# A change to a kernel

A Trainium2 kernel in raw Bass. Each change is traced through the code before it is run; then its result is given, and at the end why.

## The inputs

From the reference program:

~~~python
kernel_name = 'mk_adj_resnorm_d2_adj_r2_2bbd15'
~~~

The reference program's inputs, by name, type and shape:

~~~text
x: float32 [16, 512, 256]
adj: int32 [16, 512, 512]
L0_gnn_attn_w: float32 [3, 512]
L0_gnn_attn_b: float32 [3]
L0_gnn_W1: float32 [3, 256, 1024]
L0_gnn_b1: float32 [3, 1024]
L0_gnn_W2: float32 [3, 1024, 256]
L0_gnn_b2: float32 [3, 256]
L0_gnn_g1: float32 [3, 256]
L0_gnn_beta1: float32 [3, 256]
L0_gnn_g2: float32 [3, 256]
L0_gnn_beta2: float32 [3, 256]
L1_gnn_W_proj: float32 [256, 256]
L1_gnn_W_att: float32 [8, 64]
L1_gnn_b_att: float32 [8]
~~~

## The kernel

This version passes the check below. Parts that the changes do not touch are left out, as marked.

~~~python
from collections import defaultdict
from contextlib import ExitStack
import concourse.bass as bass
from concourse import mybir
F32 = mybir.dt.float32
BF16 = mybir.dt.bfloat16
I32 = mybir.dt.int32
ALU = mybir.AluOpType
ACT = mybir.ActivationFunctionType
AX = mybir.AxisListType
P = 128
GRAPHS, N, D = 16, 512, 256
LAYERS, FF, HEADS, HD = 3, 1024, 8, 32
T = N // P
DT = D // P
FT = FF // P
PAIRS = GRAPHS // 2
SLOTS = 2 * LAYERS
EPS = 1e-5
SLOPE = 0.2
BIG = float(2 ** 100)
LEAST = -3.0e38
BANKS = 2
PARTS = 2
# ... lines 25 to 34 stand in the diff
CONSTS = 13
class Counts:
    def __init__(self):
        self.n = defaultdict(int)
    def skip(self, name, k=1):
        self.n[name] += k
# ... lines 41 to 43 left out
    def due(self, name, k=1):
        self.n[name] += k
        return self.n[name] > 0
    def now(self, name):
        return self.n[name]
def unit_of(u):
    return u // SLOTS, u % SLOTS % 2, u % SLOTS // 2
def made(g):
    p, k = g // SLOTS - 1, g % SLOTS
    table = MADE_AT_LAST if p == PAIRS - 2 else MADE_IN_SLOT
    first = 2 * HEADS * p + sum(table[:k])
    return list(range(first, first + table[k])) if p >= 0 else []
def turned(g):
    return made(g - 1) if g else []
# ... lines 58 to 63 stand in the diff
def first_ends(g):
    p, k = g // SLOTS, g % SLOTS
    return 2 * p if k == SLOTS - 1 else 2 * p - 1 if k == 0 and p else None
def build(nc, x, adj, attn_w, attn_b, w1, b1, w2, b2, g1, beta1, g2, beta2, w_proj, w_att, b_att, out,
          scr_n, scr_t):
    ctx = ExitStack()
    with ctx:
        def sb(name, shape, dt=F32):
            return ctx.enter_context(nc.sbuf_tensor(name, shape, dt))
        def pb(name, shape, dt=F32):
            return ctx.enter_context(nc.psum_tensor(name, shape, dt))
# ... lines 75 to 81 left out
        g1_row = sb("g1_row", [P, LAYERS, D])
        g2_row = sb("g2_row", [P, LAYERS, D])
        be2_row = sb("be2_row", [P, LAYERS, D])
# ... lines 85 to 92 stand in the diff
        xs = [sb(f"xs{s}", [P, T, D + 1]) for s in range(2)]
        mask0 = [sb(f"mask0_{s}", [P, T, N], BF16) for s in range(2)]
        mask1 = [sb(f"mask1_{s}", [P, T, N], BF16) for s in range(2)]
# ... lines 96 to 99 left out
        y_att = sb("y_att", [P, T, D])
# ... lines 101 to 104 left out
        prob0 = sb("prob0", [P, T, N])
        prob1 = [sb(f"prob1_{i}", [P, T, N]) for i in range(RING)]
        junk = prob0[:].rearrange("p t (a d) -> p t a d", a=2)
        raw0 = sb("raw0", [P, 2, T])
        col0 = sb("col0", [P, T])
# ... lines 110 to 115 stand in the diff
        up0, low0 = sb("up0", [P, T]), sb("low0", [P, T])
        up1, low1 = sb("up1", [P, RING, T]), sb("low1", [P, RING, T])
# ... lines 118 to 124 left out
        b2_in = prob1[1][:].rearrange("p t n -> p (t n)")[:, 0:LAYERS * D]
        watt_in = prob1[2][:].rearrange("p t n -> p (t n)")[:, 0:2 * D]
        prod = prob1[2][:, 2, 0:D]
# ... lines 128 to 136 stand in the diff
        av1_h = av1[:].rearrange("p (t i k) -> p t i k", t=T, i=SIDE)
        ff1 = [ffn[0], av0[0], av0[1], ffn[1]]
        def xT(graph):
# ... lines 140 to 147 stand in the diff
        s_colT, s_cols = sem("colT"), sem("cols")
        s_xin = [sem("xin0"), sem("xin1")]
# ... lines 150 to 155 stand in the diff
        s_ve, s_rstd, s_shift = sem("ve"), sem("rstd"), [sem("shift0"), sem("shift1")]
        s_hn, s_hT, s_hTe, s_ff1, s_gelu = sem("hn"), sem("hT"), sem("hTe"), sem("ff1"), sem("gelu")
        s_ff2, s_ff2e, s_hmul, s_x = sem("ff2"), sem("ff2e"), sem("hmul"), sem("x")
        s_x1T, s_x1Te, s_proj, s_xpe = sem("x1T"), sem("x1Te"), sem("proj"), sem("xpe")
        s_x1, s_ends, s_out = sem("x1"), sem("ends"), sem("out")
# ... lines 161 to 166 stand in the diff
            return xin[s] if l == 0 else xs[s]
        def rows(table, l):
            return table[:, l, :].unsqueeze(1).broadcast_to([P, T, D])
        def ring(q):
            return prob1[q % RING]
# ... lines 172 to 174 left out
        def _(sp):
            def load_x(graph):
                sp.dma_start(xin[graph % 2][:, :, 0:D], nodes(x, graph)).then_inc(s_xin[graph % 2], 16)
            def load_adj(graph):
                sp.dma_start(adj_sb[:], nodes(adj, graph)).then_inc(s_adj, 16)
            def load_x0(graph):
                sp.dma_start(x0r[:], nodes(x, graph)).then_inc(s_x0, 16)
            def bcast(dst, src):
                sp.dma_start(dst, src.partition_broadcast(P)).then_inc(s_const, 16)
            def column(dst, src):
                sp.dma_start(dst, src).then_inc(s_const, 16)
            def rows_in(src, at, n):
                column(col_rows[at:at + n, :], src.rearrange("l (t p) -> (l t) p", p=P))
            def store_out(graph):
                sp.wait_ge(s_out, graph + 1)
                sp.dma_start(nodes(out, graph), o1[:]).then_inc(s_outst, 16)
# ... lines 191 to 205 left out
            for l in range(LAYERS):
                sp.dma_start(w1_sb[:, l], w1[l].rearrange("(t p) f -> p t f", p=P)).then_inc(s_wts, 16)
                sp.dma_start(w2_sb[:, l], w2[l].rearrange("(t p) f -> p t f", p=P)).then_inc(s_wts, 16)
            load_x(1)
# ... lines 210 to 245 stand in the diff
                pool.wait_ge(s_ve, c("ve"))
                nc.gpsimd.tensor_tensor(rstd[which][:], veps[which][:], mhalf[:], ALU.pow).then_inc(s_rstd, 1)
                if which not in (ATTENDED, RESIDUAL):
                    c.skip("rstd")
                else:
                    pool.wait_ge(s_rstd, c("rstd"))
                    nc.gpsimd.tensor_tensor(shift[which][:], nmean[which][:], rstd[which][:], ALU.mult).then_inc(s_shift[which], 1)
            inverse_deviation(ATTENDED)
# ... lines 254 to 269 stand in the diff
            c = Counts()
            act.wait_ge(s_colT, 1)
            nc.scalar.copy(cols[:], ffn[0][:, 0:COLS]).then_inc(s_cols, 1)
            act.wait_ge(s_cols, 1)
            c.skip("arg", -LINES)
            def straight(q, t):
                if t == 0:
                    act.wait_ge(s_nm, c("nm"))
# ... lines 278 to 284 stand in the diff
                nc.scalar.activation(dst[:, t, :], pT[t % BANKS][:], ACT.Exp).then_inc(s_prob, 1)
            def transposed(dt, l):
                act.wait_ge(s_hT, c("hT"))
                nc.scalar.activation(hT[:, dt, :], av0[dt][:], ACT.Identity, bias=be1_col[:, l, dt:dt + 1],
                                     scale=g1_col[:, l, dt:dt + 1]).then_inc(s_hTe, 1)
            def gelu(l, f):
                act.wait_ge(s_ff1, c("ff1"))
                nc.scalar.activation(G[:, f, :], ff1[f % len(ff1)][:], ACT.Gelu,
                                     bias=b1_col[:, l, f:f + 1]).then_inc(s_gelu, 1)
            def head_rows(q):
                act.wait_ge(s_av1, c("av1"))
                nc.scalar.copy(rows_of(q), av1[0:AT + HD + 1, :]).then_inc(s_oT, 1)
            def normalise(which, src, dst, done):
                act.wait_ge(s_shift[which], c(f"shift{which}"))
                for t in range(T):
                    last = nc.scalar.activation(dst[:, t, 0:D], src[:, t, :], ACT.Identity, bias=shift[which][:, t:t + 1],
                                                scale=rstd[which][:, t:t + 1])
                last.then_inc(done, 1)
            def first_network_out(graph):
                if graph > 1:
                    act.wait_ge(s_ends, graph - 1)
                normalise(RESIDUAL, x0r, l1x[graph % 2], s_x1)
            def state_out(graph, dt):
                act.wait_ge(s_x1T, c("x1T"))
                nc.scalar.copy(xT(graph)[:, dt, :], av1[:]).then_inc(s_x1Te, 1)
            def values_out(graph, t):
                s = graph % 2
# ... lines 312 to 317 stand in the diff
                probabilities(None, t)
# ... lines 319 to 324 stand in the diff
                new, heads = made(g), turned(g)
                one, two, end = sides(heads)
                att = g + 1 < UNITS
                begin, ends = begun(g), first_ends(g)
                for f in range(FT):
                    if begin is not None:
                        if f < DT:
# ... lines 332 to 338 stand in the diff
                if heads:
                    probabilities(heads[0], 0)
                    probabilities(heads[0], 1)
# ... lines 342 to 352 left out
                if ends is not None and ends % 2 == 0:
                    first_network_out(ends)
                if not att:
                    for dt in range(DT):
# ... lines 357 to 364 stand in the diff
                for q in heads[1:2]:
                    for t in range(T):
# ... lines 367 to 375 left out
                for q in heads[2:3]:
                    probabilities(q, 1)
                if att:
# ... lines 379 to 385 stand in the diff
                    probabilities(q, 3)
# ... lines 387 to 421 stand in the diff
                for t in range(T):
                    last = v.bn_aggr(mv[:, t, :], stats[:, t, :])
                last.then_inc(s_dch, 1)
                dve.wait_ge(s_dch, c("dch"))
# ... lines 426 to 433 left out
            def make_masks(s):
# ... lines 435 to 437 left out
                v.tensor_scalar(mask0[s][:], adj_sb[:], 0.0, -BIG, ALU.is_le, ALU.mult).then_inc(s_dch, 1)
                dve.wait_ge(s_dch, c("dch"))
# ... lines 440 to 442 left out
                dve.wait_ge(s_dch, c("dch"))
# ... lines 444 to 447 left out
                last.then_inc(s_masks, 1)
                dve.wait_ge(s_masks, c("masks"))
                v.tensor_scalar(own[s][:], own[s][:], 0.0, -BIG, ALU.is_le, ALU.mult).then_inc(s_dch, 1)
                dve.wait_ge(s_dch, c("dch"))
            def keep_masks(s):
                v.tensor_copy(mask1[s][:], mask0[s][:]).then_inc(s_dch, 1)
                dve.wait_ge(s_dch, c("dch"))
# ... lines 455 to 458 left out
                dve.wait_ge(s_dch, c("dch"))
            def scores(s, l):
                if l == 0:
                    dve.wait_ge(s_xin[s], c(f"xin{s}", 16))
                for a in range(2):
                    for t in range(T):
                        last = v.tensor_tensor_reduce(out=junk[:, t, a, :], in0=state(s, l)[:, t, 0:D], in1=aw_row[:, l, a, :],
                                                      scale=1.0, scalar=0.0, op0=ALU.mult, op1=ALU.add,
                                                      accum_out=raw0[:, a, t:t + 1])
                last.then_inc(s_st, 1)
# ... lines 469 to 479 stand in the diff
                dve.wait_ge(s_dch, c("dch"))
                v.tensor_tensor(up, s, nm[:], ALU.add)
                v.scalar_tensor_tensor(low, s, SLOPE, nm[:], ALU.mult, ALU.add).then_inc(s_nm, 1)
                dve.wait_ge(s_nm, c("nm"))
            def first_targets(s):
# ... lines 485 to 504 stand in the diff
                    head_targets(q, t)
                head_maxima(q)
# ... lines 507 to 513 stand in the diff
                v.reciprocal(rec0[:, t:t + 1], bank[:, D:D + 1]).then_inc(s_dch, 1)
                dve.wait_ge(s_dch, c("dch"))
                v.scalar_tensor_tensor(y_att[:, t, :], bank[:, 0:D], rec0[:, t:t + 1], state(s, l)[:, t, 0:D], ALU.mult,
                                       ALU.add).then_inc(s_av0e, 1)
# ... lines 518 to 539 left out
            def times_gain(s, l):
                h = xs[s][:, :, 0:D]
                dve.wait_ge(s_hT, c("hT", DT))
                v.tensor_tensor(h, h, rows(g1_row, l), ALU.mult).then_inc(s_hmul, 1)
            def fed_forward(s, part):
# ... lines 545 to 549 left out
                v.tensor_tensor(y, ffn[part][:].rearrange("p (t d) -> p t d", d=D), y, ALU.add).then_inc(s_ff2e, 1)
            def layer_ends(s, l):
                dve.wait_ge(s_ff2e, c("ff2e", PARTS))
                statistics(FED, xs[s])
                for t in range(T):
                    last = v.scalar_tensor_tensor(xs[s][:, t, 0:D], xs[s][:, t, 0:D], mv[:, t, 0:1], g2_row[:, l, :],
                                                  ALU.subtract, ALU.mult)
                last.then_inc(s_dch, 1)
                dve.wait_ge(s_dch, c("dch"))
                dve.wait_ge(s_rstd, c("rstd"))
                for t in range(T):
                    last = v.scalar_tensor_tensor(xs[s][:, t, 0:D], xs[s][:, t, 0:D], rstd[FED][:, t:t + 1],
                                                  be2_row[:, l, :], ALU.mult, ALU.add)
                last.then_inc(s_x, 1)
                dve.wait_ge(s_x, c("x"))
            def first_network_ends(graph):
                dve.wait_ge(s_x0, 16 * (graph + 1))
                v.tensor_tensor(x0r[:], xs[graph % 2][:, :, 0:D], x0r[:], ALU.add).then_inc(s_dch, 1)
                dve.wait_ge(s_dch, c("dch"))
                statistics(RESIDUAL, x0r)
                c.skip("rstd")
# ... lines 571 to 576 stand in the diff
            def heads_out(q):
                h, graph = q % HEADS, q // HEADS
                dve.wait_ge(s_back, c("back"))
                v.reciprocal(rec[:], av1_h[:, :, :, HD]).then_inc(s_dch, 1)
                dve.wait_ge(s_dch, c("dch"))
                if h == 0 and graph:
                    dve.wait_ge(s_outst, 16 * graph)
                v.tensor_tensor(o1[:, :, h * HD:(h + SIDE) * HD].rearrange("p t (i k) -> p t i k", i=SIDE),
                                av1_h[:, :, :, 0:HD], rec[:].unsqueeze(3).broadcast_to([P, T, SIDE, HD]),
                                ALU.mult).then_inc(s_av1e, 1)
            def ends_with(q):
                return (q + SIDE) % HEADS == 0
            def graph_sum(graph):
                dve.wait_ge(s_av1e, (graph + 1) * HEADS // SIDE)
                v.scalar_tensor_tensor(o1[:], o1[:], 0.0, l1x[graph % 2][:], ALU.max, ALU.add).then_inc(s_ends, 1)
                dve.wait_ge(s_ends, graph + 1)
                statistics(LAST, o1)
            def graph_out():
                dve.wait_ge(s_rstd, c("rstd"))
                for t in range(T):
                    last = v.tensor_scalar(o1[:, t, :], o1[:, t, :], mv[:, t, 0:1], rstd[LAST][:, t:t + 1],
                                           ALU.subtract, ALU.mult)
                last.then_inc(s_out, 1)
            for b in xin + xs:
                v.memset(b[:, :, D:D + 1], 1.0)
# ... lines 602 to 608 stand in the diff
            products = prod.rearrange("p (h k) -> p h k", h=HEADS)
            for dt in range(DT):
                for a in range(2):
                    v.tensor_tensor(products, wp_sb[:, dt, 0:D].rearrange("p (h k) -> p h k", h=HEADS),
                                    watt[:, :, a, :], ALU.mult).then_inc(s_dch, 1)
                    dve.wait_ge(s_dch, c("dch"))
                    v.tensor_reduce(wp_sb[:, dt, D + a * HEADS:D + (a + 1) * HEADS], products, AX.X, ALU.add).then_inc(s_dch, 1)
                    dve.wait_ge(s_dch, c("dch"))
# ... lines 617 to 628 stand in the diff
            for t in range(T):
# ... lines 630 to 632 left out
            held = []
            for g in range(UNITS):
                (p, s, l), (_, s2, l2) = unit_of(g), unit_of(g + 1)
                k = g % SLOTS
                att = g + 1 < UNITS
                new = made(g)
                one, two, end = sides(turned(g))
                begin, ends = begun(g), first_ends(g)
# ... lines 641 to 645 left out
                if att:
# ... lines 647 to 665 stand in the diff
                    attention(s2, l2, *new[1:2])
                for i, q in enumerate(new[:-1]):
# ... lines 668 to 681 left out
                if k >= SLOTS - 2:
                    keep_masks(k - SLOTS + 2)
                    if p < PAIRS - 1:
# ... lines 685 to 722 stand in the diff
        @block.tensor
        def _(pe):
# ... lines 725 to 728 left out
            te = nc.tensor
            c.skip("prob", -BANKS)
            prob_at, arg_at = {}, {}
            at = T
            for g in range(UNITS):
# ... lines 734 to 740 stand in the diff
            spent, opened, turning = [0], [0], [0]
            def spread(row, col):
                for t in range(T):
                    last = te.transpose(row[:, t * P:(t + 1) * P], col[:, t:t + 1].broadcast_to([P, P]), ident[:])
                return last
            def first_target_row():
# ... lines 747 to 758 stand in the diff
                    pe.wait_ge(s_prob, c.now("prob"))
                for j in range(T):
                    last = te.transpose(pT[t % BANKS][:, j * P:(j + 1) * P], src[:, t, j * P:(j + 1) * P], ident[:])
                last.then_inc(s_pt, 1)
                prob_at[q, t] = c.n["prob"] + BANKS
            def attend(s, l, u, t):
# ... lines 765 to 767 left out
                if c.due("av0e"):
                    pe.wait_ge(s_av0e, c.now("av0e"))
                for j in range(T):
                    last = te.matmul(av0[t % BANKS][:, 0:D + 1], prob0[:, t, j * P:(j + 1) * P], state(s, l)[:, j, :],
                                     start=j == 0, stop=j == T - 1)
                last.then_inc(s_av0, 1)
# ... lines 774 to 780 stand in the diff
                    for i in range(SIDE):
                        last = te.matmul(av1[i * AT:i * AT + HD + 1, :], xp[q // HEADS % 2][:, j, q % HEADS + i, :],
# ... lines 783 to 797 left out
            def first_product(l, f):
                if f == 0:
                    pe.wait_ge(s_hTe, c("hTe", DT))
                if f in (0, len(ff1) - 1):
                    if c.due("ff2e"):
                        pe.wait_ge(s_ff2e, c.now("ff2e"))
# ... lines 804 to 809 left out
            def second_product(l, n):
                t, quarter = n // 4, n % 4
                if n in (0, 3):
# ... lines 813 to 819 stand in the diff
                if at + D == T // PARTS * D and quarter == 3:
                    last.then_inc(s_ff2, 1)
            def state_in(graph, dt):
                if dt == 0:
                    pe.wait_ge(s_x1, graph + 1)
                    if spent[0]:
                        pe.wait_ge(s_av1e, spent[0])
                else:
                    pe.wait_ge(s_x1Te, DT * graph + dt)
                turning[0] += 1
                for t in range(T):
                    last = te.transpose(av1[:, t * P:(t + 1) * P], l1x[graph % 2][:, t, dt * P:(dt + 1) * P], ident[:])
                last.then_inc(s_x1T, 1)
            def project(graph, t):
                if t == 0:
                    pe.wait_ge(s_x1Te, DT * graph + DT)
                    if spent[0]:
                        pe.wait_ge(s_av1e, spent[0])
                    opened[0] += 1
                else:
                    pe.wait_ge(s_xpe, T * graph + t)
                for dt in range(DT):
# ... lines 842 to 847 stand in the diff
                between(0)
                turn(unit, 1, prob0)
# ... lines 850 to 861 stand in the diff
            attention(0, 0, 0, lambda i: None)
            for dt in range(DT):
# ... lines 864 to 866 left out
            pe.wait_ge(s_wts, 16 * 2 * LAYERS)
            for g in range(UNITS):
                (_, s, l), (_, s2, l2) = unit_of(g), unit_of(g + 1)
                new, heads = made(g), turned(g)
                one, two, end = sides(heads)
# ... lines 872 to 881 stand in the diff
                        second_product(l, 4 + dt)
                    for t in range(T):
# ... lines 884 to 895 stand in the diff
                for t in range(T):
                    for q in heads[:1]:
                        if t == 2:
                            second_product(l, t)
# ... lines 900 to 907 stand in the diff
                    last_graph_begins()
                if one is not None:
                    attend_heads(one)
                for t in range(T):
                    for q in heads[1:2]:
                        turn(q, t, ring(q))
                    if att or t >= DT:
# ... lines 915 to 924 stand in the diff
                    second_product(l, 10 + t)
                    if t == 0 and two is not None:
                        attend_heads(two)
                    if t == 1 and att:
                        for dt in range(DT):
# ... lines 930 to 961 stand in the diff
_INS = ["x", "adj", "L0_gnn_attn_w", "L0_gnn_attn_b", "L0_gnn_W1", "L0_gnn_b1", "L0_gnn_W2", "L0_gnn_b2",
# ... lines 963 to 979 left out
~~~

## The check

Each version is built for the chip and then run in the instruction-level simulator with its race detector on. The run must end, and the outputs must be finite and agree with the reference within bounds. A version can fail by a data race, a semaphore race, a deadlock, NaN or inf, wrong values, a read of memory that it has not written, or a refusal by the build. The simulator fills memory that was never written with NaN and refuses most reads of bytes that still belong to an earlier tile. The race detector takes semaphore waits and drains, with what follows from them, as order. Queue order serves between TensorE's matmuls and transposes, except in the row-tile case below; on another engine it does not order a compute instruction's write after an earlier compute instruction's read, whatever the distance. It also counts as data races, when nothing orders them, two engines on one PSUM bank and 32-partition quadrant, reads included; two matmuls from different row tiles of one tiling mode into one bank and quadrant; and two Pool instructions in which different Q7 cores both read or both write the same 16 partitions, the cores being counted from each operand's start partition. A wait on an engine's compute instruction covers its earlier compute instructions. Most reads of SBUF or PSUM bytes last written under another tensor's name are refused, padding included.

## Change 1, to the kernel above

~~~diff
--- before.py
+++ after.py
@@ -25,10 +25,11 @@
 SIDE = 2
 AT = P // SIDE
 RING = 6
-LINES = 4
+LINES = 3
+ROWS = 2
 UNITS = PAIRS * SLOTS
 MADE_IN_SLOT = [3, 3, 3, 3, 2, 2]
-MADE_AT_LAST = [3, 3, 3, 4, 3, 0]
+MADE_AT_LAST = [3, 3, 3, 3, 3, 1]
 LAST_HEADS = (PAIRS - 1) * 2 * HEADS
 ATTENDED, RESIDUAL, FED, LAST = range(4)
 COLS = LAYERS * (2 * DT + FT)
@@ -58,6 +59,9 @@
 def sides(heads):
     ends = [h - 1 if h % SIDE else None for h in heads] + 4 * [None]
     return ends[0], ends[1], ends[2] if ends[2] is not None else ends[3]
+def ended(g):
+    spent = [two for two in sides(turned(g - 1)) if two is not None and (two + SIDE) % HEADS == 0] if g else []
+    return spent[0] // HEADS if spent else None
 def begun(g):
     p, k = g // SLOTS - 1, g % SLOTS
     return None if p < 0 else {0: 2 * p, 2: 2 * p + 1}.get(k)
@@ -85,8 +89,8 @@
         aw_row = sb("aw_row", [P, LAYERS, 2, D])
         ab_row = sb("ab_row", [P, LAYERS])
         ba_row = sb("ba_row", [P, HEADS])
-        bias = sb("bias", [P, LAYERS, D], BF16)
-        ones_b = sb("ones_b", [P, P], BF16)
+        bias = sb("bias", [P, D], BF16)
+        select = sb("select", [P, LAYERS], BF16)
         ident = sb("ident", [P, P])
         mhalf = sb("mhalf", [P, T])
         xin = [sb(f"xin{s}", [P, T, D + 1]) for s in range(2)]
@@ -110,6 +114,7 @@
         raw1 = [sb(f"raw1_{s}", [P, T, 2 * HEADS]) for s in range(2)]
         s1 = [sb(f"s1_{s}", [P, T, HEADS]) for s in range(2)]
         line = sb("line", [P, LINES, N])
+        trow1 = sb("trow1", [P, ROWS, N])
         mx = sb("mx", [P, T])
         zneg = sb("zneg", [P, T])
         nm = sb("nm", [P, T])
@@ -128,9 +133,8 @@
         col_rows = prob1[3][0:COLS, 0, 0:P]
         piece = [prob1[4][:].rearrange("p t n -> p (t n)")[:, i * LAYERS * D // 2:(i + 1) * LAYERS * D // 2].bitcast(BF16)
                  for i in range(3)]
-        bias_flat = bias[:].rearrange("p l d -> p (l d)")
         ffn = [pb(f"ffn{i}", [P, N]) for i in range(BANKS)]
-        trow = pb("trow", [P, N])
+        trow0 = pb("trow", [P, N])
         pT = [pb(f"pT{i}", [P, N]) for i in range(BANKS)]
         av0 = [pb(f"av0_{i}", [P, N]) for i in range(BANKS)]
         av1 = pb("av1", [P, N])
@@ -140,8 +144,14 @@
             h = graph * HEADS
             if graph == GRAPHS - 1:
                 return hT
-            free = h - 1 if graph % 2 else h + 1 if graph == GRAPHS - 2 else h + 3
-            return ring(free)[:, 0:DT, :]
+            return ring(room(graph))[:, 0:DT, :]
+        def targets_of(graph):
+            if graph == GRAPHS - 1:
+                return y_att[0:HEADS, 0:DT, :].rearrange("p t n -> p (t n)")
+            return ring(room(graph))[0:HEADS, DT, :]
+        def room(graph):
+            h = graph * HEADS
+            return h - 1 if graph % 2 else h + 1 if graph == GRAPHS - 2 else h + 3
         def sem(name):
             return ctx.enter_context(nc.semaphore(name))
         s_const, s_wts, s_setup, s_init, s_idn = sem("const"), sem("wts"), sem("setup"), sem("init"), sem("idn")
@@ -150,6 +160,8 @@
         s_x0, s_adj, s_outst = sem("x0"), sem("adj"), sem("outst")
         s_masks = sem("masks")
         s_st, s_trow, s_mt, s_nm = sem("st"), sem("trow"), sem("mt"), sem("nm")
+        s_rowsT, s_rows, s_rowst, s_mt1 = sem("rowsT"), sem("rows"), sem("rowst"), sem("mt1")
+        s_trow1 = [sem(f"trow1_{i}") for i in range(ROWS)]
         s_line, s_arg, s_pt, s_prob = sem("line"), sem("arg"), sem("pt"), sem("prob")
         s_av0, s_av0e = sem("av0"), sem("av0e")
         s_av1, s_oT, s_back, s_av1e = sem("av1"), sem("oT"), sem("back"), sem("av1e")
@@ -161,6 +173,7 @@
         s_dch = sem("dch")
         s_passed = sem("passed")
         block = ctx.enter_context(nc.Block())
+        rows_dram = nc.dram_tensor("rows_dram", (GRAPHS, HEADS, N), F32, kind="Internal").ap()
         def nodes(dram, graph):
             return dram.rearrange("g (t p) d -> g p t d", p=P)[graph]
         def state(s, l):
@@ -210,36 +223,68 @@
             sp.wait_ge(s_masks, 1)
             load_adj(1)
             load_x0(0)
-            for p in range(PAIRS):
+            def store_rows(graph):
+                sp.wait_ge(s_rows, graph + 1)
+                sp.dma_start(rows_dram[graph], targets_of(graph)).then_inc(s_rowst, 16)
+                sp.wait_ge(s_rowst, 16 * (graph + 1))
+            def load_row(q):
+                if q >= ROWS:
+                    sp.wait_ge(s_mt1, q - ROWS + 1)
+                sp.dma_start(trow1[:, q % ROWS, :],
+                             rows_dram[q // HEADS, q % HEADS].partition_broadcast(P)).then_inc(s_trow1[q % ROWS], 16)
+            def load_rows(heads):
+                for q in heads:
+                    if (q + ROWS) // HEADS == q // HEADS:
+                        load_row(q + ROWS)
+            def first_rows(graph):
+                store_rows(graph)
+                for q in range(graph * HEADS, graph * HEADS + ROWS):
+                    load_row(q)
+            for g in range(UNITS):
+                p, k = g // SLOTS, g % SLOTS
                 last = p == PAIRS - 1
-                if not last:
+                new = made(g)
+                if k == 0 and not last:
                     sp.wait_ge(s_masks, 2 * p + 2)
                     load_adj(2 * p + 2)
                     sp.wait_ge(s_av0e, (SLOTS * p + 1) * T)
                     load_x(2 * p + 2)
+                if begun(g) is not None and begun(g) % 2 == 0:
+                    first_rows(begun(g))
+                load_rows(new[:1])
+                if ended(g) is not None:
+                    store_out(ended(g))
+                if begun(g) is not None and begun(g) % 2:
+                    first_rows(begun(g))
+                load_rows(new[1:2])
+                if k == 0 and not last:
                     sp.wait_ge(s_av0e, (SLOTS * p + 2) * T)
                     load_x(2 * p + 3)
-                if p > 1:
-                    store_out(2 * p - 3)
-                if p:
+                if k == SLOTS - 2 and not last:
+                    sp.wait_ge(s_masks, 2 * p + 3)
+                    load_adj(2 * p + 3)
+                load_rows(new[2:])
+                if k == 1 and p:
                     sp.wait_ge(s_x1, 2 * p)
                     load_x0(2 * p)
-                    store_out(2 * p - 2)
-                if not last:
-                    sp.wait_ge(s_masks, 2 * p + 3)
-                    load_adj(2 * p + 3)
-                sp.wait_ge(s_x1, 2 * p + 1)
-                load_x0(2 * p + 1)
-            for graph in range(GRAPHS - 3, GRAPHS):
-                store_out(graph)
+                if k == SLOTS - 1:
+                    sp.wait_ge(s_x1, 2 * p + 1)
+                    load_x0(2 * p + 1)
+            first_rows(GRAPHS - 2)
+            load_rows(range(LAST_HEADS, LAST_HEADS + 3))
+            store_out(GRAPHS - 3)
+            load_rows(range(LAST_HEADS + 3, LAST_HEADS + HEADS))
+            first_rows(GRAPHS - 1)
+            load_rows(range(LAST_HEADS + HEADS, GRAPHS * HEADS))
+            store_out(GRAPHS - 2)
+            store_out(GRAPHS - 1)
             sp.wait_ge(s_outst, 16 * GRAPHS)
         @block.gpsimd
         def _(pool):
             c = Counts()
             nc.gpsimd.memset(ident[:], 0.0).then_inc(s_idn, 1)
-            nc.gpsimd.memset(ones_b[:], 1.0).then_inc(s_idn, 1)
             nc.gpsimd.memset(mhalf[:], -0.5).then_inc(s_idn, 1)
-            pool.wait_ge(s_idn, 3)
+            pool.wait_ge(s_idn, 2)
             nc.gpsimd.affine_select(out=ident[:], in_=ident[:], compare_op=ALU.not_equal, fill=1.0, base=0,
                                     pattern=[[-1, P]], channel_multiplier=1).then_inc(s_idn, 1)
             def inverse_deviation(which):
@@ -254,16 +299,17 @@
             for g in range(UNITS):
                 if g:
                     inverse_deviation(FED)
-                if first_ends(g) is not None:
+                if g + 1 == UNITS:
+                    inverse_deviation(RESIDUAL)
+                if ended(g) is not None:
+                    inverse_deviation(LAST)
+                if first_ends(g) is not None and g + 1 < UNITS:
                     inverse_deviation(RESIDUAL)
                 if g + 1 < UNITS:
                     inverse_deviation(ATTENDED)
-                for two in sides(turned(g)):
-                    if two is not None and (two + SIDE) % HEADS == 0:
-                        inverse_deviation(LAST)
             inverse_deviation(FED)
             inverse_deviation(RESIDUAL)
-            for graph in range(GRAPHS - 2, GRAPHS):
+            for graph in range(GRAPHS - 3, GRAPHS):
                 inverse_deviation(LAST)
         @block.scalar
         def _(act):
@@ -278,7 +324,8 @@
                 if c.due("arg"):
                     act.wait_ge(s_arg, c.now("arg"))
                 src, low = (prob0, low0[:, t:t + 1]) if q is None else (ring(q), low1[:, q % RING, t:t + 1])
-                nc.scalar.activation(line[:, t % LINES, :], src[:, t, :], ACT.Identity, bias=low, scale=SLOPE).then_inc(s_line, 1)
+                c.skip("straight")
+                nc.scalar.activation(line[:, c.now("straight") % LINES, :], src[:, t, :], ACT.Identity, bias=low, scale=SLOPE).then_inc(s_line, 1)
             def probabilities(q, t):
                 act.wait_ge(s_pt, c("pt"))
                 dst = prob0 if q is None else ring(q)
@@ -312,6 +359,9 @@
                 act.wait_ge(s_proj, c("proj"))
                 nc.scalar.copy(xp[s][:, t, :, 0:HD], av1[:, 0:D].rearrange("p (h k) -> p h k", h=HEADS))
                 nc.scalar.copy(raw1[s][:, t, :], av1[:, D:D + 2 * HEADS]).then_inc(s_xpe, 1)
+            def targets_out(graph):
+                act.wait_ge(s_rowsT, graph + 1)
+                nc.scalar.copy(targets_of(graph), av1[0:HEADS, :]).then_inc(s_rows, 1)
             for t in range(T):
                 straight(None, t)
             for t in range(T):
@@ -319,6 +369,7 @@
             normalise(ATTENDED, y_att, xs[0], s_hn)
             for dt in range(DT):
                 transposed(dt, 0)
+            held = []
             for g in range(UNITS):
                 p, s, l = unit_of(g)
                 _, s2, l2 = unit_of(g + 1)
@@ -332,7 +383,11 @@
                             state_out(begin, f)
                         elif f < DT + T:
                             values_out(begin, f - DT)
+                        elif f == DT + T:
+                            targets_out(begin)
                     gelu(l, f)
+                for q in held:
+                    straight(q, T - 1)
                 if att:
                     straight(None, 0)
                     straight(None, 1)
@@ -357,8 +412,9 @@
                         state_out(GRAPHS - 2, dt)
                     for t in range(T):
                         values_out(GRAPHS - 2, t)
+                    targets_out(GRAPHS - 2)
                 for q in new[:1]:
-                    for t in range(T):
+                    for t in range(T - (q == new[-1])):
                         straight(q, t)
                 if one is not None and not att:
                     head_rows(one)
@@ -379,7 +435,7 @@
                     for dt in range(DT):
                         transposed(dt, l2)
                 for q in new[1:2]:
-                    for t in range(T):
+                    for t in range(T - (q == new[-1])):
                         straight(q, t)
                 for q in heads[2:3]:
                     probabilities(q, 2)
@@ -387,35 +443,38 @@
                 for q in heads[3:]:
                     for t in range(T):
                         probabilities(q, t)
-                if not att:
-                    for t in range(T):
-                        straight(LAST_HEADS, t)
                 for q in new[2:]:
-                    for t in range(T):
+                    for t in range(T - (q == new[-1])):
                         straight(q, t)
                 if end is not None:
                     head_rows(end)
-                if ends is not None and ends % 2:
-                    first_network_out(ends)
-            for h in range(LAST_HEADS, GRAPHS * HEADS):
+                held = new[-1:]
+                if g and first_ends(g - 1) is not None and first_ends(g - 1) % 2:
+                    first_network_out(first_ends(g - 1))
+            for q in held:
+                straight(q, T - 1)
+            for h in range(LAST_HEADS - 1, GRAPHS * HEADS):
                 n = h - LAST_HEADS
-                if n == 2:
-                    first_network_out(GRAPHS - 1)
                 for t in range(T):
                     if h + 1 < GRAPHS * HEADS:
                         straight(h + 1, t)
                     probabilities(h, t)
-                    if n == 3 and t % 2:
-                        state_out(GRAPHS - 1, t // 2)
-                    if n == 5:
+                    if n == 2 and t < DT:
+                        state_out(GRAPHS - 1, t)
+                    if n == 3:
                         values_out(GRAPHS - 1, t)
-                    if n and h % SIDE == 0 and t == 1:
+                    if h % SIDE == 0 and t == (1 if n != 2 else 2):
                         head_rows(h - SIDE)
+                if n == 1:
+                    first_network_out(GRAPHS - 1)
+                if n == 3:
+                    targets_out(GRAPHS - 1)
             head_rows(GRAPHS * HEADS - SIDE)
         @block.vector
         def _(dve):
             c = Counts()
             v = nc.vector
+            at = [0]
             def aggregate(which):
                 dve.wait_ge(s_dch, c("dch"))
                 dve.sem_inc(s_passed, 1)
@@ -469,11 +528,10 @@
                 dve.wait_ge(s_st, c("st"))
                 v.tensor_scalar(col0[:], raw0[:, 0, :], ab_row[:, l:l + 1], None, ALU.add).then_inc(s_dch, 1)
                 dve.wait_ge(s_dch, c("dch"))
-            def masked_targets(out_, mask, t):
-                return v.tensor_tensor_reduce(out=out_[:, t, :], in0=trow[:], in1=mask[:, t, :], scale=1.0, scalar=LEAST,
+            def masked_targets(out_, targets, mask, t):
+                return v.tensor_tensor_reduce(out=out_[:, t, :], in0=targets, in1=mask[:, t, :], scale=1.0, scalar=LEAST,
                                               op0=ALU.add, op1=ALU.max, accum_out=mx[:, t:t + 1])
             def maxima(s, up, low):
-                dve.wait_ge(s_mt, c("mt"))
                 v.scalar_tensor_tensor(zneg[:], mx[:], -1.0, s, ALU.mult, ALU.subtract).then_inc(s_dch, 1)
                 dve.wait_ge(s_dch, c("dch"))
                 v.scalar_tensor_tensor(nm[:], zneg[:], SLOPE, zneg[:], ALU.mult, ALU.min).then_inc(s_dch, 1)
@@ -485,20 +543,22 @@
                 dve.wait_ge(s_trow, c("trow"))
                 dve.sem_inc(s_passed, 1)
                 for t in range(T):
-                    last = masked_targets(prob0, mask0[s], t)
+                    last = masked_targets(prob0, trow0[:], mask0[s], t)
                 last.then_inc(s_mt, 1)
+                dve.wait_ge(s_mt, c("mt"))
                 maxima(col0[:], up0[:], low0[:])
             def head_targets(q, t):
                 if t == 0:
-                    dve.wait_ge(s_trow, c("trow"))
+                    dve.wait_ge(s_trow1[q % ROWS], 16 * (q // ROWS + 1))
                     if q >= RING:
                         before = q - RING
                         dve.wait_ge(s_back if before % SIDE else s_av1, before // SIDE + 1)
                     dve.sem_inc(s_passed, 1)
-                last = masked_targets(ring(q), mask1[q // HEADS % 2], t)
+                last = masked_targets(ring(q), trow1[:, q % ROWS, :], mask1[q // HEADS % 2], t)
                 if t == T - 1:
-                    last.then_inc(s_mt, 1)
+                    last.then_inc(s_mt1, 1)
             def head_maxima(q):
+                dve.wait_ge(s_mt1, q + 1)
                 maxima(s1[q // HEADS % 2][:, :, q % HEADS], up1[:, q % RING, :], low1[:, q % RING, :])
             def head_line(q):
                 for t in range(T):
@@ -507,7 +567,8 @@
             def exponents(q, t):
                 dve.wait_ge(s_line, c("line"))
                 m, up = (prob0[:, t, :], up0[:, t:t + 1]) if q is None else (ring(q)[:, t, :], up1[:, q % RING, t:t + 1])
-                v.scalar_tensor_tensor(m, m, up, line[:, t % LINES, :], ALU.add, ALU.max).then_inc(s_arg, 1)
+                at[0] += 1
+                v.scalar_tensor_tensor(m, m, up, line[:, at[0] % LINES, :], ALU.add, ALU.max).then_inc(s_arg, 1)
             def attended(s, l, t):
                 bank = av0[t % BANKS]
                 dve.wait_ge(s_av0, c("av0"))
@@ -571,6 +632,7 @@
             def graph_begins(graph):
                 s = graph % 2
                 dve.wait_ge(s_xpe, T * (graph + 1))
+                dve.wait_ge(s_rowst, 16 * (graph + 1))
                 v.tensor_tensor(s1[s][:], raw1[s][:, :, 0:HEADS], ba_row[:].unsqueeze(1).broadcast_to([P, T, HEADS]),
                                 ALU.add).then_inc(s_dch, 1)
                 dve.wait_ge(s_dch, c("dch"))
@@ -602,7 +664,7 @@
             for b in xp:
                 v.memset(b[:, :, :, HD:HD + 1], 1.0)
             v.memset(bias[:], 0.0).then_inc(s_init, 1)
-            dve.wait_ge(s_idn, 4)
+            dve.wait_ge(s_idn, 3)
             make_masks(0)
             dve.wait_ge(s_const, 16 * CONSTS)
             watt = watt_in.rearrange("p (h a k) -> p h a k", h=HEADS, a=2)
@@ -617,12 +679,18 @@
             v.tensor_tensor(be1_in, be1_in, b2_in, ALU.add).then_inc(s_dch, 1)
             dve.wait_ge(s_dch, c("dch"))
             dve.wait_ge(s_init, 1)
+            for l in range(LAYERS):
+                last = v.tensor_reduce(select[:, l:l + 1], ident[:, 3 * l:3 * l + 3], AX.X, ALU.max)
+            last.then_inc(s_dch, 1)
+            dve.wait_ge(s_dch, c("dch"))
             for i in range(3):
                 v.tensor_copy(piece[i], be1_in).then_inc(s_dch, 1)
                 dve.wait_ge(s_dch, c("dch"))
                 v.tensor_tensor(be1_in, be1_in, piece[i], ALU.subtract)
-                v.scalar_tensor_tensor(bias_flat, piece[i], ident[:, i:i + 1], bias_flat, ALU.mult, ALU.add).then_inc(s_dch, 1)
-                dve.wait_ge(s_dch, c("dch"))
+                for l in range(LAYERS):
+                    v.scalar_tensor_tensor(bias[:], piece[i][:, l * D:(l + 1) * D], ident[:, 3 * l + i:3 * l + i + 1], bias[:],
+                                           ALU.mult, ALU.add).then_inc(s_dch, 1)
+                    dve.wait_ge(s_dch, c("dch"))
             dve.sem_inc(s_setup, 1)
             scores(0, 0)
             first_targets(0)
@@ -647,19 +715,28 @@
                     first_targets(s2)
                 else:
                     first_network_ends(ends)
+                done = ended(g)
+                if done is not None:
+                    graph_sum(done)
                 for q in held:
                     for t in range(T):
                         exponents(q, t)
+                if done is not None:
+                    graph_out()
                 held = new[-1:]
-                if begin is not None:
-                    graph_begins(begin)
-                for t in range(T):
-                    for q in new[:1]:
+                soon = new[:1] if begin is None or begin % 2 else []
+                for t in range(T):
+                    for q in soon:
                         head_targets(q, t)
                     if att:
                         exponents(None, t)
+                for q in soon:
+                    head_maxima(q)
+                if begin is not None:
+                    graph_begins(begin)
                 for q in new[:1]:
-                    head_maxima(q)
+                    if not soon:
+                        head_line(q)
                 if att:
                     if ends is not None:
                         first_network_ends(ends)
@@ -685,38 +762,33 @@
                         make_masks(k - SLOTS + 2)
                 if two is not None:
                     heads_out(two)
-                    if ends_with(two):
-                        graph_sum(two // HEADS)
-                        graph_out()
                 if not att:
                     graph_begins(GRAPHS - 2)
                     head_line(LAST_HEADS)
-                    head_line(LAST_HEADS + 1)
                 fed_forward(s, 1)
                 if end is not None:
                     heads_out(end)
-                    if ends_with(end):
-                        graph_sum(end // HEADS)
-                        graph_out()
-            for h in range(LAST_HEADS, GRAPHS * HEADS):
+            for h in range(LAST_HEADS - 1, GRAPHS * HEADS):
                 n = h - LAST_HEADS
+                done = h % SIDE and ends_with(h - 1 - SIDE)
                 for t in range(T):
                     exponents(h, t)
                     if h + 2 < GRAPHS * HEADS:
                         head_targets(h + 2, t)
-                    if t == 1 and n > SIDE and h % SIDE:
+                    if t == 1 and n > 0 and h % SIDE:
                         heads_out(h - 1 - SIDE)
+                        if done:
+                            graph_sum((h - 1 - SIDE) // HEADS)
                 if h + 2 < GRAPHS * HEADS:
                     head_maxima(h + 2)
+                if n > 0 and done:
+                    graph_out()
+                if n == -1:
+                    layer_ends(1, LAYERS - 1)
                 if n == 0:
-                    layer_ends(1, LAYERS - 1)
-                if n == 1:
                     first_network_ends(GRAPHS - 1)
-                if n == 5:
+                if n == 4:
                     graph_begins(GRAPHS - 1)
-                if n > SIDE and h % SIDE and ends_with(h - 1 - SIDE):
-                    graph_sum(GRAPHS - 2)
-                    graph_out()
             heads_out(GRAPHS * HEADS - SIDE)
             graph_sum(GRAPHS - 1)
             graph_out()
@@ -734,7 +806,7 @@
                 for unit in made(g - 1)[-1:] + [("x", g + 1)] * (g + 1 < UNITS) + made(g)[:-1]:
                     arg_at[unit] = at
                     at += T
-            for q in range(LAST_HEADS, GRAPHS * HEADS):
+            for q in range(LAST_HEADS - 1, GRAPHS * HEADS):
                 arg_at[q] = at
                 at += T
             arg_at["x", 0] = 0
@@ -747,12 +819,7 @@
                 pe.wait_ge(s_st, c("st"))
                 if c.due("mt"):
                     pe.wait_ge(s_mt, c.now("mt"))
-                spread(trow, raw0[:, 1, :]).then_inc(s_trow, 1)
-            def target_row(q):
-                pe.wait_ge(s_xpe, T * (q // HEADS + 1))
-                if c.due("mt"):
-                    pe.wait_ge(s_mt, c.now("mt"))
-                spread(trow, raw1[q // HEADS % 2][:, :, HEADS + q % HEADS]).then_inc(s_trow, 1)
+                spread(trow0, raw0[:, 1, :]).then_inc(s_trow, 1)
             def turn(q, t, src):
                 pe.wait_ge(s_arg, arg_at[q] + t + 1)
                 if c.due("prob"):
@@ -774,7 +841,7 @@
             def attend_heads(q):
                 pe.wait_ge(s_prob, prob_at[q + 1, T - 1])
                 pe.wait_ge(s_x1Te, turning[0])
-                pe.wait_ge(s_xpe, T * opened[0])
+                pe.wait_ge(s_rows, opened[0])
                 if spent[0]:
                     pe.wait_ge(s_av1e, spent[0])
                 for j in range(T):
@@ -813,7 +880,7 @@
                     pe.wait_ge(s_gelu, c("gelu", 2))
                 part, at = t // (T // PARTS), t % (T // PARTS) * D
                 if quarter == 0:
-                    te.matmul(ffn[part][:, at:at + D], ones_b[:], bias[:, l, :], start=True, stop=False)
+                    te.matmul(ffn[part][:, at:at + D], select[:, l:l + 1].broadcast_to([P, P]), bias[:], start=True, stop=False)
                 for f in range(quarter * FT // 4, (quarter + 1) * FT // 4):
                     last = te.matmul(ffn[part][:, at:at + D], G[:, f, t * P:(t + 1) * P], w2_sb[:, l, f, :],
                                      start=False, stop=f == FT - 1)
@@ -842,6 +909,11 @@
                     last = te.matmul(av1[:, 0:D + 2 * HEADS], xT(graph)[:, dt, t * P:(t + 1) * P], wp_sb[:, dt, :],
                                      start=dt == 0, stop=dt == DT - 1)
                 last.then_inc(s_proj, 1)
+            def targets_in(graph):
+                pe.wait_ge(s_xpe, T * (graph + 1))
+                for t in range(T):
+                    last = te.transpose(av1[0:HEADS, t * P:(t + 1) * P], raw1[graph % 2][:, t, HEADS:2 * HEADS], ident[:])
+                last.then_inc(s_rowsT, 1)
             def attention(s, l, u, between):
                 unit = ("x", u)
                 turn(unit, 0, prob0)
@@ -850,12 +922,11 @@
                 attend(s, l, u, 0)
                 turn(unit, 2, prob0)
                 attend(s, l, u, 1)
-                between(1)
                 turn(unit, 3, prob0)
                 attend(s, l, u, 2)
-                between(2)
+                between(1)
                 attend(s, l, u, 3)
-            pe.wait_ge(s_idn, 4)
+            pe.wait_ge(s_idn, 3)
             pe.wait_ge(s_const, 16 * CONSTS)
             te.transpose(ffn[0][:, 0:COLS], col_rows, ident[0:COLS, 0:COLS]).then_inc(s_colT, 1)
             first_target_row()
@@ -872,10 +943,7 @@
                 att = g + 1 < UNITS
                 begin = begun(g)
                 def between(i):
-                    if i != 1:
-                        second_product(l, 4 + i // 2)
-                    elif len(new) > 1:
-                        target_row(new[1])
+                    second_product(l, 4 + i)
                 def last_graph_begins():
                     for dt in range(DT):
                         state_in(GRAPHS - 2, dt)
@@ -884,12 +952,15 @@
                         project(GRAPHS - 2, t)
                         if t < DT:
                             second_product(l, 6 + t)
+                    targets_in(GRAPHS - 2)
                 for f in range(FT):
                     if begin is not None:
                         if f < DT:
                             state_in(begin, f)
                         elif f < DT + T:
                             project(begin, f - DT)
+                        elif f == DT + T:
+                            targets_in(begin)
                     if f == FT - 3 and att:
                         first_target_row()
                     first_product(l, f)
@@ -900,8 +971,6 @@
                         turn(q, t, ring(q))
                     if t != 2 or not heads:
                         second_product(l, t)
-                    if t == 0 and new:
-                        target_row(new[0])
                 if att:
                     attention(s2, l2, g + 1, between)
                 else:
@@ -915,10 +984,6 @@
                         second_product(l, 6 + t)
                 if one is not None:
                     heads_back(one)
-                if len(new) > 2:
-                    target_row(new[2])
-                if not att:
-                    target_row(LAST_HEADS)
                 for t in range(T):
                     for q in heads[2:3]:
                         turn(q, t, ring(q))
@@ -930,32 +995,28 @@
                             transpose_state(s2, dt)
                     if t == 1 and two is not None:
                         heads_back(two)
-                if len(new) > 3:
-                    target_row(new[3])
                 for q in heads[3:]:
                     for t in range(T):
                         turn(q, t, ring(q))
-                if not att:
-                    target_row(LAST_HEADS + 1)
                 second_product(l, 14)
                 if end is not None:
                     attend_heads(end)
                 second_product(l, 15)
                 if end is not None:
                     heads_back(end)
-            for h in range(LAST_HEADS, GRAPHS * HEADS):
+            for h in range(LAST_HEADS - 1, GRAPHS * HEADS):
                 n = h - LAST_HEADS
-                if h + 2 < GRAPHS * HEADS:
-                    target_row(h + 2)
                 for t in range(T):
                     turn(h, t, ring(h))
-                    if n == 3 and t % 2:
-                        state_in(GRAPHS - 1, t // 2)
-                    if n == 5:
+                    if n == 2 and t < DT:
+                        state_in(GRAPHS - 1, t)
+                    if n == 3:
                         project(GRAPHS - 1, t)
-                    if n and h % SIDE == 0 and t == 1:
+                    if h % SIDE == 0 and t == (1 if n != 2 else 2):
                         attend_heads(h - SIDE)
-                if n and h % SIDE == 0:
+                if n == 3:
+                    targets_in(GRAPHS - 1)
+                if h % SIDE == 0:
                     heads_back(h - SIDE)
             attend_heads(GRAPHS * HEADS - SIDE)
             heads_back(GRAPHS * HEADS - SIDE)
~~~

### Trace

1. Hunks in order.
- Constants: LINES 4→3, ROWS=2, MADE_AT_LAST becomes [3,3,3,3,3,1]; `ended(g)` is added.
- SBUF/PSUM: `bias` [P,D] bf16, `select` [P,3] bf16, no `ones_b`, new `trow1` [P,2,512], `trow` renamed `trow0`.
- `targets_of`/`room`: ring row DT, or `y_att` for graph 15. New semaphores rowsT, rows, rowst, mt1, trow1_0/1, and DRAM `rows_dram`.
- SP: loop per unit, with row stores, row loads and moved output stores.
- Pool: s_idn total 3; LAST moved.
- ACT: `targets_out`, line index by count, held last tile, tail from head 111.
- DVE: heads read `trow1`; `graph_sum`/`graph_out` moved; bias built in rows 3l+i.
- PE: `target_row` gone, `targets_in` added, bias matmul uses `select`, tail from 111.

2. Bias. `select[:, l]` is the max over `ident[:, 3l:3l+3]`: one on rows 3l..3l+2. `bias` rows 3l+i get piece i of layer l, each add followed by a dch wait, after the memset (`s_init`, 1). The product sums three pieces into every output row, as intended. `ident` is finished by s_idn 3 (memset, memset, select), awaited by DVE and PE. The arithmetic closes.

3. Space: `trow1` adds 4096 bytes per partition; `line` gives back 2048, `bias` 1024, `ones_b` 256. Growth is under 1 KiB.

4. Line slots. ACT's count starts at 1 and so does `at[0]`; the orders are held t=3, x, new heads without the last tile, against DVE's held 0..3, x, new[:-1]. They agree, three tiles ahead. `c.due("arg")` starts at -3. For made(47)=[111], ACT issues tiles 0..2 in the unit and tile 3 after the loop; DVE reads them in the tail at h=111. This holds.

5. Is the targets row free where ACT writes it? At k=0 an even graph uses ring(h+3), the slot of head h-3. Heads h-4,h-3 were attended in the previous unit, and `state_in` waits av1e. Head h+3 is written after `graph_begins`, which waits `s_rowst`. At k=2 an odd graph uses ring(h-1), written again by head h-1 in `attention` after `graph_begins`. Graph 14 uses the slot of 113 (old head 107, attended at the end of unit 46). Closed by the rowst wait.

6. Bank av1. `targets_in` waits `s_xpe` T*(graph+1); `attend_heads` waits `s_rows` against `opened[0]`. ACT's copy is therefore ordered with PE on this bank. GpSimd and DMA do not touch PSUM here, which the Trainium skill's PSUM page forbids.

7. Row loads. `load_row(q)` waits `s_mt1 >= q-1`, which means head q-2's targets are done; DVE waits `s_trow1[q%2] >= 16*(q//2+1)`. Each semaphore has one load in flight. At k=2, SP loads 8 after head 6 and 9 after head 7; DVE runs head 6, `graph_begins`, head 7, head 8, so no cycle forms. Rows 6 and 7 came from heads 4 and 5 in k=1, before SP's `s_x1` wait there.

8. Moved statistics. Pool's order FED, (unit 47: RESIDUAL), LAST, RESIDUAL, ATTENDED matches DVE's: `graph_sum` comes before the later `first_network_ends`, and in unit 47 after it. Three LAST remain for 13, 14, 15. `first_network_out` of an odd graph now runs at the end of k=1, after `graph_sum` at the start of k=1 gives its `s_ends`. Closed.

9. Tail, first part. SP: `first_rows(14)`, then load_rows(112..114) up to row 116, waiting s_mt1≥115 (head 114, targets at h=112). Then `store_out(13)` waits s_out≥14, given at the end of h=113. DVE's `heads_out(112)` at h=115 waits s_outst≥16*14=224, which that store supplies. Row 117 is loaded after head 115 (h=113), in time for h=115. Rows 118 and 119 follow from heads 116 and 117; `first_rows(15)` stores after ACT's n==3 copy, and DVE's `graph_begins(15)` at n==4 waits for it. Rows 120 and 121 wait heads 118 and 119 (h=116, 117). No cycle so far.

10. Tail, last part. SP next runs `load_rows(range(LAST_HEADS + HEADS, GRAPHS * HEADS))`, heads 120..127, and only then `store_out(GRAPHS - 2)`. Does DVE need that store before the loads can finish? The loads go 120→122, 121→123, ..., 125→127; 126 and 127 skip since q+2 leaves the graph. `load_row(127)` executes `sp.wait_ge(s_mt1, 126)`. Count 126 is reached when head 125 finishes, as heads 0..125 give one increment each at `t == T - 1`.

11. Head 125 is written by DVE at h=123 (`head_targets(h + 2, t)`). There: t=0 runs exponents and head_targets(125,0); t=1 runs them again, then `heads_out(h - 1 - SIDE)`, that is heads_out(120), since n=11>0 and 123 is odd. In it h=120%8=0 and graph=15, so `if h == 0 and graph: dve.wait_ge(s_outst, 16 * graph)` waits for 240.

12. Which stores reach 240? Only stores 0..14, fifteen increments of 16. Before `store_out(14)` the semaphore stands at 14*16=224. SP cannot issue store 14 until s_mt1 is 126; DVE cannot reach t=3 of head 125 until s_outst is 240. s_mt1 stays at 125 and s_outst at 224. No other engine increments either semaphore. `graph_out` for graph 14 ended at h=121, so s_out is already 15: the store waits only behind the row loads in SP's sequence.

13. Could DMA queue freedom help? The wait sits on the issuing sequencer, and the Trainium skill's DMA page says semaphore waits happen there before dispatch; so the store is not issued. The contrast with step 9 is telling: there the store came after three heads' loads only. PE and ACT then stall behind head 123's remaining tiles.

14. Weighing: the other new accesses close on printed waits; the riskiest of them, the targets row in the ring, closes on `s_rowst`. The cycle of steps 10 to 12 is met on every schedule, late in the tail. The forecast is a hang between SP at row 127 and DVE at heads_out(120).

Verdict before the run: it deadlocks (chance of passing: 4 in 100).

### Result

The version deadlocked.

~~~text
DeadlockException: Deadlock detected!
simulate(): machine quiescent with 23 timeline(s) still parked — deadlock:
  core 0 I-14484: parked on SemWait { wait: SyncWait { sync_type: semaphore, id: 111, ant_name: Some("outst"), wait_mode: sem_ge_imm, wait_value: Some(240), wait_reg: None }, receive_overhead_ns: 7 }
  core 0 I-25025: parked on SemWait { wait: SyncWait { sync_type: semaphore, id: 124, ant_name: Some("arg"), wait_mode: sem_ge_imm, wait_value: Some(687), wait_reg: None }, receive_overhead_ns: 12 }
  core 0 I-492: parked on SemWait { wait: SyncWait { sync_type: semaphore, id: 120, ant_name: Some("mt1"), wait_mode: sem_ge_imm, wait_value: Some(126), wait_reg: None }, receive_overhead_ns: 0 }
[cut]
~~~

## Trying a fix

Steps 10 to 12 hold: `outst` 240 is DVE's wait in `heads_out(120)`, `mt1` 126 is SP's in `load_row(127)`, and `arg` 687 is PE's in `turn(123, 2, ring(123))`. The message is cut after these. Store 14 must be issued before SP waits on head 125.

~~~diff
--- before.py
+++ after.py
@@ -276,6 +276,7 @@
             load_rows(range(LAST_HEADS + 3, LAST_HEADS + HEADS))
             first_rows(GRAPHS - 1)
-            load_rows(range(LAST_HEADS + HEADS, GRAPHS * HEADS))
+            load_rows(range(LAST_HEADS + HEADS, LAST_HEADS + HEADS + 3))
             store_out(GRAPHS - 2)
+            load_rows(range(LAST_HEADS + HEADS + 3, GRAPHS * HEADS))
             store_out(GRAPHS - 1)
             sp.wait_ge(s_outst, 16 * GRAPHS)
~~~

Rows up to 124 are loaded before the store, which waits for `s_out` 15, given at the end of h=121; DVE needs only row 123 by then. Row 125 follows the store and needs head 123, done at h=121. Thus 240 arrives without head 125. Row counts, semaphore totals and space stay the same. The remaining risk is a race or wrong value that the deadlock hid; the earlier waits close on paper, so a pass is likely. Chance of passing: 88 in 100.

The patched version passed the check.

The pass confirms the cure: the store of graph 14 now precedes the loads of rows 125 to 127, and nothing else moved. Given up: row 125 must wait for `s_out` 15, though head 123 alone would release it. By the code, splitting one head later, at `LAST_HEADS + HEADS + 4`, would also break the cycle, since the load of row 125 waits only for `s_mt1` 124. The patched version was not run on a chip.

## Why change 1 failed

SP executes its waits in program order, so a store behind a load inherits that load's wait. Before the change SP had no row loads: the last three `store_out` calls stood in their own loop, and none queued behind a wait on a later head's targets. A chip would likely hang too (not run): the Trainium skill's page on hangs names unsatisfiable semaphore waits as a cause.

The trace in hindsight. The forecast was right. Steps 10 to 12 decided it, and their counts hold.

Step 8 is false in "in unit 47 after it": unit 47 has no `graph_sum`. `ended(47)` looks at `made(45)`, heads 105 to 107, whose pairs start at 104 and 106; neither closes a graph, so it is None. Graph 12 ends in unit 46. The three remaining LAST calls recount correctly as 13, 14 and 15.

The failing run shows that DVE reached h = 123. The patched version's pass agrees with the closures in steps 2 to 9 but tests none of them alone. Step 4's ACT order rests partly on left-out lines.

To carry over. When prefetch loads and output stores share one in-order DMA issuer, check for each load's wait whether the engine that satisfies it must first pass a wait on a store queued behind that load, especially in the tail.
